# A change to a kernel

A Trainium2 kernel in raw Bass. Each change is traced through the code before it is run; then its result is given, and at the end why.

## The inputs

From the reference program:

~~~python
kernel_name = 'mk_xattn_seq_d1_seqx_r2_71ac46'
~~~

The reference program's inputs, by name, type and shape:

~~~text
x: float32 [16, 1024, 512]
ctx_1024: float32 [16, 64, 512]
mask_BxSxS2_ik1: int32 [16, 1024, 64]
L0_xattn_Wq: float32 [512, 1024]
L0_xattn_bq: float32 [1024]
L0_xattn_Wk: float32 [512, 1024]
L0_xattn_bk: float32 [1024]
L0_xattn_Wv: float32 [512, 1024]
L0_xattn_bv: float32 [1024]
L0_xattn_Wo: float32 [1024, 512]
L0_xattn_bo: float32 [512]
L0_xattn_gamma: float32 [512]
L0_xattn_beta: float32 [512]
~~~

## The kernel

This version passes the check below. Parts that the changes do not touch are left out, as marked.

~~~python
from contextlib import ExitStack
import concourse.bass as bass
from concourse import mybir
F32 = mybir.dt.float32
F16 = mybir.dt.float16
BF16 = mybir.dt.bfloat16
I32 = mybir.dt.int32
ALU = mybir.AluOpType
ACT = mybir.ActivationFunctionType
AX = mybir.AxisListType
P = 128
B, T, D = 16, 1024, 512
H, DK, NK = 16, 64, 64
HD = H * DK
# ... lines 15 to 20 stand in the diff
UB = T // TT
UNITS = GB * UB
NU = B * UB
TB = TT // P
KC = GB * NK
GT = NP * DC // 2
UT = NP * GB
QU = 4
FT = GT + UT
SBANKS, GBANKS, OBANKS, RBANKS = 2, 4, 3, 4
# ... lines 31 to 33 left out
V_SCALE, U_SCALE, P_SCALE = 32.0, 64.0, 1024.0
MASKED = -1.0e30
# ... lines 36 to 39 left out
def build(nc, xT, x, ctxT, maskT, wk, wqT, wv, wo, bk, bq, bv, bo, gamma, beta,
          sel_sum_d, sel_bc_d, part_d, eye_d, out):
    scores_d = nc.dram_tensor("scores", (NU - UB, P, NP * TT), F32, kind="Internal").ap()
    u_d = nc.dram_tensor("u_halves", (B, P, NP * 2 * D), F16, kind="Internal").ap()
    with ExitStack() as ctx:
# ... lines 45 to 51 stand in the diff
        part = sb("part", [P, 2])
        eye, minus_ones = sb("eye", [P, P]), sb("minus_ones", [1, P])
        ps_both = ctx.enter_context(nc.psum_tensor("ps_both", [P, 512], F32))
        scores_phase(nc, xT, ctxT, maskT, wk, wqT, wv, wo, bk, bq, bv, sel_bc_d, scores_d, u_d,
                     s32, sel_bc, score_max, least, key_max, early_max, neg_early,
                     ((sel_sum[:, :, :], sel_sum_d), (part[:, :], part_d), (eye[:, :], eye_d)), minus_ones,
# ... lines 58 to 69 stand in the diff
    pe.matmul(out, lhs_hi, rhs_hi, start=first, stop=False)
    pe.matmul(out, lhs_hi, rhs_lo, start=False, stop=False)
# ... lines 72 to 77 left out
def project_heads(pe, banks, w_hi, w_lo, ctx_hi, ctx_lo, ready, pairs=range(NP)):
    for p in pairs:
        o = banks[p // 4][:, (p % 4) * KC:(p % 4 + 1) * KC]
        cols = slice(p * P, (p + 1) * P)
        for c in range(DC):
            mm = split_product(pe, o, (w_hi[:, c, cols], w_lo[:, c, cols]),
                               (ctx_hi[:, c, :], ctx_lo[:, c, :]), c == 0, c == DC - 1)
        if p % 4 == 3:
            mm.then_inc(ready, 1)
def rows_of(h):
# ... lines 88 to 95 stand in the diff
        for k, (values, weights) in enumerate(((v_hi, w_hi), (v_hi, w_lo), (v_lo, w_hi))):
            for bank, (p, b) in zip(banks[two:two + 2], tiles[two:two + 2]):
                for h in range(2):
                    rows = rows_of_values(p, h)
                    mm = pe.matmul(bank[rows_of(h), :], values[rows, p, b * NK:(b + 1) * NK], weights[rows, p, :],
                                   start=(k == 0), stop=(k == 2), skip_group_check=True)
    return mm
def scores_phase(nc, xT, ctxT, maskT, wk, wqT, wv, wo, bk, bq, bv, sel_bc_d, scores_d, u_d,
                 s32, sel_bc, score_max, least, key_max, early_max, neg_early, constants, minus_ones,
                 sel_sum, ps_both):
    with ExitStack() as ctx:
        def sb(name, shape, dt=F32):
            return ctx.enter_context(nc.sbuf_tensor(name, shape, dt))
        def sem(name):
            return ctx.enter_context(nc.semaphore(name))
        def bank(name):
# ... lines 112 to 116 left out
        w32 = sb("w32", [P, 2, 1024])
        bkv = sb("bkv", [P, 2, NP])
        bq32, bq2 = sb("bq32", [P, NP]), sb("bq2", [P, NP, 2], F16)
        ctx32 = sb("ctx32", [P, DC, KC])
        ctx_hi, ctx_lo = sb("ctx_hi", [P, DC, KC], F16), sb("ctx_lo", [P, DC, KC], F16)
        kv32 = sb("kv32", [P, NP, KC])
# ... lines 123 to 133 stand in the diff
        ps_k = [bank("ps_k0"), ps_both]
        w_in = [sem(f"w_in{i}") for i in range(8)]
        staged_in = [sem(f"staged_in{i}") for i in range(2)]
        w_hi_done, w_lo_done = sem("w_hi_done"), sem("w_lo_done")
        small_in, bq_done = sem("small_in"), sem("bq_done")
        ctx_in, ctx_hi_done, ctx_lo_done = sem("ctx_in"), sem("ctx_hi_done"), sem("ctx_lo_done")
        x_in = [sem(f"x_in{i}") for i in range(2)]
        x_hi_done, x_lo_done = sem("x_hi_done"), sem("x_lo_done")
        mask_in, mask_ready = sem("mask_in"), sem("mask_ready")
        kv_summed, kv32_done, first_summed = sem("kv_summed"), sem("kv32_done"), sem("first_summed")
        kv_hi_done, kv_lo_done = sem("kv_hi_done"), sem("kv_lo_done")
        c_summed, c_parts_done, c_added, c_ready = (sem(n) for n in ("c_summed", "c_parts_done", "c_added", "c_ready"))
        f_summed, f_hi_done, f_lo_done = sem("f_summed"), sem("f_hi_done"), sem("f_lo_done")
        s_summed, s_out, s_masked = sem("s_summed"), sem("s_out"), sem("s_masked")
        least_steps, max_steps = sem("least_steps"), sem("max_steps")
        constants_in, key_max_done = sem("constants_in"), sem("key_max_done")
        early_local, early_global, early_done = sem("early_local"), sem("early_global"), sem("early_done")
        early_taken, all_seen = sem("early_taken"), sem("all_seen")
        s_stored = [sem(f"s_stored{i}") for i in range(2)]
        u_stored = [sem(f"u_stored{i}") for i in range(2)]
        weights = (wk, wqT, wv, wo)
# ... lines 155 to 171 left out
        def w_loaded(i):
            return (w_in[i], 16) if i < 8 else (staged_in[i % 2], 16 * ((i - 8) // 2 + 1))
# ... lines 174 to 180 left out
        early_folds = {3: (0, 1), 5: (2, 3)}
        FIRST_EARLY = 2
# ... lines 183 to 189 stand in the diff
        @block.sync
        def _(sp):
            def load_weight(i):
                if i >= 10:
                    sp.wait_ge(w_lo_done, i - 1)
# ... lines 195 to 202 stand in the diff
            def load_x(n, b, u):
                sp.wait_ge(x_lo_done, n + 1)
# ... lines 205 to 215 stand in the diff
                             s32[:, u % 2, :, :].rearrange("r p t -> r (p t)")).then_inc(s_stored[u % 2], 16)
# ... lines 217 to 225 stand in the diff
            for half, w in enumerate((bk, bv)):
                sp.dma_start(bkv[:, half, :], w).then_inc(small_in, 16)
            sp.dma_start(bq32[:, :], bq).then_inc(small_in, 16)
            for i in range(5):
                load_weight(i)
# ... lines 231 to 251 stand in the diff
                        load_sel()
                        for to, of in constants:
                            sp.dma_start(to, of).then_inc(constants_in, 16)
# ... lines 255 to 264 left out
            with sp.Fori(1, NG - 1) as g:
                group(g, False, False)
# ... lines 267 to 273 stand in the diff
            pe.sem_inc(s_summed, 2 * NP)
            def project_keys(g):
# ... lines 276 to 281 left out
            def project_first_keys():
                pe.wait_ge(ctx_lo_done, 1)
                for i in range(4):
# ... lines 285 to 287 left out
                    for j in range(2):
                        cols = slice((2 * i + j) * P, (2 * i + j + 1) * P)
                        for c in range(DC):
                            mm = split_product(pe, ps_k[i % 2][:, j * KC:(j + 1) * KC], (wk_hi[:, c, cols], wk_lo[:, c, cols]),
                                               (ctx_hi[:, c, :], ctx_lo[:, c, :]), c == 0, c == DC - 1)
                    mm.then_inc(first_summed, 1)
# ... lines 294 to 299 left out
            def bias(g):
                for p in range(NP):
                    for k, half in enumerate((kv_hi, kv_lo)):
                        for h in range(2):
                            mm = pe.matmul(ps_k[h][:, 2 * p:2 * p + 2], half[rows_of(h), p, :], bq2[rows_of(h), p, :],
                                           start=(k == 0), stop=(k == 1), skip_group_check=True)
                mm.then_inc(c_summed, 1)
            def fold_q(g, p, first):
# ... lines 308 to 314 left out
                for c in range(DC):
                    cols = slice(c * P, (c + 1) * P)
                    for k, (weights, keys) in enumerate(((wq_hi, kv_hi), (wq_lo, kv_hi), (wq_hi, kv_lo))):
                        for h in range(2):
                            mm = pe.matmul(tiles[h][:, cols], weights[rows_of(h), p, cols], keys[rows_of(h), p, :],
                                           start=(k == 0), stop=(k == 2), skip_group_check=True)
                mm.then_inc(f_summed, 2)
            def before_quad(g, q, first):
# ... lines 323 to 327 left out
                pe.wait_ge(f_lo_done, u_tile(g, q, 0)[0] + QU)
# ... lines 329 to 332 left out
            def scores(g, u, first, last):
                n, b = g * UNITS + u, u // UB
                pe.wait_ge(x_lo_done, n + 3)
                for p in range(NP):
                    if u == 0 and p in late_folds(first):
# ... lines 338 to 350 stand in the diff
                        project_values(g, first)
                    if p in quads(u, first):
                        fold_o(g, quads(u, first)[p])
                    if u == UNITS - 1 and not last and p in early_folds:
                        for pair in early_folds[p]:
# ... lines 356 to 385 left out
        def _(act):
# ... lines 387 to 401 left out
            def kv_out(i, half):
                if not (isinstance(i, int) and i == 0):
                    act.wait_ge(kv_lo_done, i)
                for p in range(NP):
                    if p % 4 == 0:
                        act.wait_ge(kv_summed, 2 * i + p // 4 + 1)
                    act.activation(kv32[:, p, :], ps_k[p // 4][:, (p % 4) * KC:(p % 4 + 1) * KC], ACT.Identity,
                                   bias=bkv[:, half, p:p + 1], scale=1 / (W_SCALE * CTX_SCALE)).then_inc(kv32_done, 1)
# ... lines 410 to 415 left out
            def round_kv(i, scale):
                act.wait_ge(kv32_done, NP * (i + 1))
                act.activation(kv_hi[:, :, :], kv32[:, :, :], ACT.Copy, scale=scale).then_inc(kv_hi_done, 1)
            def round_g(g, p):
                if p == 0 and not (isinstance(g, int) and g == 0):
                    act.wait_ge(s_summed, (g * UNITS + 1) * NP + EARLY)
# ... lines 422 to 441 stand in the diff
                    act.wait_ge(f_summed, g * FT + GT)
                    act.wait_ge(c_summed, g + 1)
# ... lines 444 to 446 left out
                if u == 3 and not last:
                    act.wait_ge(f_summed, g * FT + FT)
                    kv_out(2 * g + 2, 0)
                act.wait_ge(s_stored[u % 2], g * (8 * UNITS) + 16 * (u // 2 + 1))
                if u % UB == 0:
                    act.wait_ge(c_ready, 2 * g + u // UB + 1)
                for p in range(NP):
# ... lines 454 to 467 left out
                    if u == UNITS - 1 and not last and p in early_folds:
                        for pair in early_folds[p]:
                            round_g(g + 1, pair)
                    if p == NP // 2 and not (last and u == UNITS - 1):
# ... lines 472 to 479 stand in the diff
                        early_exps(p - 3)
            def early_exps(i):
                if i == 0:
                    act.wait_ge(early_done, 1)
                    act.wait_ge(s_masked, NU * NP)
# ... lines 485 to 491 left out
            act.activation(bq2[:, :, 0], bq32[:, :], ACT.Copy, scale=W_SCALE).then_inc(bq_done, 1)
# ... lines 493 to 511 left out
        def _(dve):
            dve.sem_inc(x_lo_done, 2)
            dve.sem_inc(mask_ready, 1)
            dve.sem_inc(f_lo_done, GBANKS)
            dve.sem_inc(s_masked, NP)
            dve.memset(score_max[:, :], MASKED).then_inc(max_steps, 1)
            dve.memset(tile_max[:, :], MASKED).then_inc(max_steps, 1)
            dve.memset(least[:, :], 0.0).then_inc(least_steps, 1)
            dve.memset(minus_ones[:, :], -1.0)
            dve.wait_ge(least_steps, 1)
            def split_weight(i):
                dve.wait_ge(w_hi_done, i + 1)
                hi, lo, w = weight_parts(i)
                dve.scalar_tensor_tensor(lo, w, W_SCALE, hi, ALU.mult, ALU.subtract).then_inc(w_lo_done, 1)
            def split_ctx(g):
                dve.wait_ge(ctx_hi_done, g + 1)
                dve.scalar_tensor_tensor(ctx_lo[:, :, :], ctx32[:, :, :], CTX_SCALE, ctx_hi[:, :, :],
                                         ALU.mult, ALU.subtract).then_inc(ctx_lo_done, 1)
            def split_x(g, u):
                dve.wait_ge(x_hi_done, g * UNITS + u + 1)
                dve.scalar_tensor_tensor(x_lo[:, u % 2, :, :], x32[:, u % 2, :, :], X_SCALE, x_hi[:, u % 2, :, :],
                                         ALU.mult, ALU.subtract).then_inc(x_lo_done, 1)
            def split_kv(i, scale):
                dve.wait_ge(kv_hi_done, i + 1)
                dve.scalar_tensor_tensor(kv_lo[:, :, :], kv32[:, :, :], scale, kv_hi[:, :, :],
                                         ALU.mult, ALU.subtract).then_inc(kv_lo_done, 1)
            def split_g(g, p):
# ... lines 539 to 545 stand in the diff
                for j in range(QU):
                    i, f = u_tile(g, q, j)
                    dve.wait_ge(f_hi_done, i + 1)
                    dve.scalar_tensor_tensor(u_half(q, j, 1), ps_f[f % GBANKS][:, :], U_SCALE / (W_SCALE * V_SCALE),
                                             u_half(q, j, 0), ALU.mult, ALU.subtract).then_inc(f_lo_done, 1)
            def bias(g):
# ... lines 552 to 556 left out
                for h in range(2):
                    parts = ps_k[h][:, 0:2 * NP].rearrange("r (p k) -> r p k", k=2)
                    dve.wait_ge(c_parts_done, 2 * g + h + 1)
                    dve.scalar_tensor_tensor(c_sum[:, h, :], parts[:, :, 1], 1 / (W_SCALE * K_SCALE), c_parts[:, h, :],
                                             ALU.mult, ALU.add).then_inc(c_added, 1)
# ... lines 562 to 578 stand in the diff
                dve.wait_ge(max_steps, k + 2)
# ... lines 580 to 592 stand in the diff
                            split_g(g, pair)
                        if p in (0, 2):
# ... lines 595 to 602 left out
                    if last and u == UNITS - 1 and p == 0:
                        take_early_max(n * NP)
# ... lines 605 to 611 stand in the diff
                        split_kv(2 * g + 1, V_SCALE)
                    if u == 3 and p == 1 and not last:
# ... lines 614 to 622 left out
                        split_x(g, u + 1)
                    if first and u < 3 and p in split_behind[u]:
# ... lines 625 to 632 stand in the diff
                for u in range(UNITS):
                    mask_scores(g, u, first, last)
            split_ctx(0)
            dve.wait_ge(bq_done, 1)
            dve.scalar_tensor_tensor(bq2[:, :, 1], bq32[:, :], W_SCALE, bq2[:, :, 0],
                                     ALU.mult, ALU.subtract).then_inc(bq_done, 1)
# ... lines 639 to 651 left out
            dve.wait_ge(max_steps, NU * NP + 3)
# ... lines 653 to 658 left out
def output_phase(nc, x, scores_d, u_d, bo, gamma, beta, out,
                 s32, sel_sum, sel_bc, part, eye, minus_ones, score_max, neg_max, neg_early,
                 ps_sum):
    HT = TT // 2
    with ExitStack() as ctx:
        def sb(name, shape, dt=F32):
            return ctx.enter_context(nc.sbuf_tensor(name, shape, dt))
        def sem(name):
            return ctx.enter_context(nc.semaphore(name))
        def bank(name):
            return ctx.enter_context(nc.psum_tensor(name, [P, 512], F32))
        u2 = sb("u2", [P, 2, NP, 2, D], F16)
        p_hi, p_lo = sb("p_hi", [P, 2, NP, TT], F16), sb("p_lo", [P, 2, NP, TT], F16)
        y32 = sb("y32", [P, UNITS, TB, D])
        gamma_b, beta_b, bo_b = sb("gamma_b", [P, D]), sb("beta_b", [P, D]), sb("bo_b", [P, D])
        max_one = sb("max_one", [1, 1])
        rise, tiny_first = sb("rise", [P, 1]), sb("tiny_first", [P, 1])
# ... lines 676 to 681 stand in the diff
        less_mean, minus_one = sb("less_mean", [P, TB]), sb("minus_one", [P, 1])
        r32, rest = ps_sum[:, HT:2 * HT], ps_sum[:, 0:HT]
        ps_bc = [bank(f"ps_bc{i}") for i in range(RBANKS)]
        ps_o = [bank(f"ps_o{i}") for i in range(OBANKS)]
        bo_in, affine_in, consts_done = sem("bo_in"), sem("affine_in"), sem("consts_done")
        max_turned, max_found, max_spread, max_done = (sem(n) for n in (
            "max_turned", "max_found", "max_spread", "max_done"))
        rise_done, tiny_done = sem("rise_done"), sem("tiny_done")
# ... lines 690 to 696 stand in the diff
        p_hi_done, p_lo_done = sem("p_hi_done"), sem("p_lo_done")
        o_written = sem("o_written")
        o_summed, y_added, mean_done = sem("o_summed"), sem("y_added"), sem("mean_done")
        eps_added, rstd_done, shift_done = sem("eps_added"), sem("rstd_done"), sem("shift_done")
        normed, scaled, shifted, bo_filled = sem("normed"), sem("scaled"), sem("shifted"), sem("bo_filled")
        last_centered, last_shifted = sem("last_centered"), sem("last_shifted")
        y_stored = [sem(f"y_stored{i}") for i in range(UNITS)]
# ... lines 704 to 706 left out
        def pieces(n, half):
            if by_tokens(n):
                return [(j, 2 * j, half) for j in (0, 2, 1, 3)]
            return [(j, 4 * (j % 2) + 2 * half, j // 2) for j in range(RBANKS)]
        def piece(n, i):
            return pieces(n, i // RBANKS)[i % RBANKS]
        def of_pairs(a, first, th):
# ... lines 714 to 719 stand in the diff
        def o_since(first, u, t):
            return OBANKS if first else {0: 2, 1: 4, 2: 2, 3: 4}.get(u * TB + t, OBANKS)
# ... lines 722 to 730 left out
        def scores_of(u):
            return (s32 if u % UNITS < 2 else s_more)[:, u % 2, :, :]
        def tokens(a, b, u):
            t0 = (u % UB) * TT
# ... lines 735 to 737 left out
        def _(sp):
            def load_scores(n, u):
                if not isinstance(n, int) or n >= UNITS:
                    sp.wait_ge(p_scaled, (n - UNITS + 1) * NP)
# ... lines 742 to 767 left out
            def group(g, first, last):
                for u in range(UNITS):
# ... lines 770 to 773 left out
                    if u % UB == 0 and not (last and u == UB):
                        if not (first and u == 0):
                            sp.wait_ge(o_summed, (g * UNITS + u) * TB + 2 * TB)
# ... lines 777 to 783 left out
            for t in range(TB):
                sp.wait_ge(last_shifted, t + 1)
                sp.dma_start(tokens(out, B - 1, UNITS - 1)[:, t, :], y32[:, UNITS - 1, t, :])\
                  .then_inc(y_stored[UNITS - 1], 16)
            for i in range(UNITS - 1):
                sp.wait_ge(y_stored[i], 16 + 16 * NG)
            sp.wait_ge(y_stored[UNITS - 1], 16 + 16 * (NG - 1 + TB))
        @block.tensor
        def _(pe):
            pe.sem_inc(o_summed, 2 * TB)
            pe.sem_inc(e_summed, 1)
# ... lines 795 to 804 stand in the diff
                    pe.wait_ge(r_all_done, n + 1)
# ... lines 806 to 816 stand in the diff
                more, more2 = not (last and u == UNITS - 1), not (last and u >= UNITS - 2)
                if u % UB == 0:
                    pe.wait_ge(u_in[b], 16 * g + 16)
                for k, (t, p) in enumerate(products(first, u)):
                    if p == 0:
                        pe.wait_ge(bo_filled, n * TB + t + 1)
# ... lines 823 to 831 left out
                    elif t == 0 and p == 0:
# ... lines 833 to 839 stand in the diff
                for u in range(UNITS):
                    unit(g, u, first, last)
            def write_once(o):
                pe.matmul(o[:, :], sel_bc[:, 0, 0, :], sel_bc[:, 0:2, :, :].rearrange("r p t k -> r (p t k)"),
                          start=True, stop=True).then_inc(o_written, 1)
            pe.matmul(ps_bc[0][0:1, 0:P], score_max[:, 0:1], eye[:, :], start=True, stop=True).then_inc(max_turned, 1)
# ... lines 846 to 859 left out
        def _(act):
            def exps(n, u, half):
                if not isinstance(n, int) or n >= UB:
                    act.wait_ge(s_in[u % UNITS], 4 * n - 4 * (u % UNITS) + (16 if u % UNITS >= UB else 0))
# ... lines 864 to 871 left out
            def round_p(n, s, *which):
                for i in which:
                    j, first_pair, th = piece(n, i)
# ... lines 875 to 979 left out
        def _(dve):
            dve.sem_inc(p_lo_done, RBANKS)
            dve.sem_inc(y_added, TB)
            dve.sem_inc(shift_done, TB)
            def invert(n, tiny=TINY):
                dve.wait_ge(e_summed, n + 1)
                dve.tensor_scalar(den[:, :], ps_sum[:, 0:HT], tiny, None, ALU.add).then_inc(den_done, 1)
# ... lines 987 to 992 left out
            def third_part(n, s=None):
                s = n % 2 if s is None else s
                dve.wait_ge(r_mid_done, n + 1)
                if not (isinstance(n, int) and n < 2):
                    dve.wait_ge(r_spread, (n - 1) * NP)
                dve.scalar_tensor_tensor(r_all[:, s, :], r_mid[:, :], part[:, 1:2], rest, ALU.mult, ALU.add)\
                   .then_inc(r_all_done, 1)
# ... lines 1000 to 1006 stand in the diff
                at = lambda a: of_pairs(a[:, s, :, :], first_pair, th)
                dve.tensor_tensor(at(p_lo), of_bank(j), at(p_hi), ALU.subtract).then_inc(p_lo_done, 1)
            def residual(g, u, t, first):
# ... lines 1010 to 1013 left out
                dve.wait_ge(o_summed, k + 1 + 2 * TB)
# ... lines 1015 to 1018 left out
                dve.wait_ge(y_added, k + 1 + TB)
# ... lines 1020 to 1036 left out
            def half(n, u, h, behind_first=None, behind_third=None):
# ... lines 1038 to 1096 left out
        def _(pool):
# ... lines 1098 to 1114 left out
            def affine(g, u, t):
                k = (g * UNITS + u) * TB + t + 1
                y = y32[:, u, t, :]
                pool.wait_ge(normed, k)
# ... lines 1119 to 1130 stand in the diff
def kernel(**inputs):
    import numpy as np
    import concourse.bacc as bacc
    from concourse.bass_utils import run_bass_kernel_spmd
# ... lines 1135 to 1151 stand in the diff
    heads = heads.reshape(HD)
    turned = np.roll(np.arange(B), -1)
    context = a["ctx_1024"].transpose(2, 0, 1).reshape(DC, P, B, NK)
    arrays = {
# ... lines 1156 to 1158 left out
        "maskT": a["mask_BxSxS2_ik1"].transpose(0, 2, 1)[turned],
        "wk": a["Wk"].reshape(DC, P, 4, 2 * P).transpose(2, 1, 0, 3).reshape(4, P, 2 * D),
        "wqT": a["Wq"].T.reshape(4, 2, P, D).transpose(0, 2, 1, 3).reshape(4, P, 2 * D),
        "wv": a["Wv"][:, heads].reshape(DC, P, HD),
# ... lines 1163 to 1169 stand in the diff
    aps = {}
    for name, v in arrays.items():
        arrays[name] = v = np.ascontiguousarray(v)
# ... lines 1173 to 1178 left out
~~~

## The check

Each version is built for the chip and then run in the instruction-level simulator with its race detector on. The run must end, and the outputs must be finite and agree with the reference within bounds. A version can fail by a data race, a semaphore race, a deadlock, NaN or inf, wrong values, a read of memory that it has not written, or a refusal by the build. The simulator fills memory that was never written with NaN and refuses most reads of bytes that still belong to an earlier tile.

## Change 1, to the kernel above

~~~diff
--- before.py
+++ after.py
@@ -15,6 +15,7 @@
 HK = H * NK
 DC = D // P
 NP = HD // P
+HALF = NK // 2
 GB = 2
 NG = B // GB
 TT = 512
@@ -45,7 +46,7 @@
         def sb(name, shape, dt=F32, scope=ctx):
             return scope.enter_context(nc.sbuf_tensor(name, shape, dt))
         s32 = sb("s32", [P, 2, NP, TT])
-        sel_sum, sel_bc = sb("sel_sum", [P, NP // 2, 32]), sb("sel_bc", [P, NP, 2, P], BF16)
+        sel_sum, sel_bc = sb("sel_sum", [P, 2, 32]), sb("sel_bc", [P, NP // 2, 2, P], BF16)
         least = sb("least", [P, 1])
         score_max, key_max, neg_max = sb("score_max", [P, 1]), sb("key_max", [P, 1]), sb("neg_max", [P, 1])
         early_max, neg_early = sb("early_max", [P, 1]), sb("neg_early", [P, 1])
@@ -58,12 +59,19 @@
                      sel_sum, ps_both)
         output_phase(nc, x, scores_d, u_d, bo, gamma, beta, out,
                      s32, sel_sum, sel_bc, part, eye, minus_ones, score_max, neg_max, neg_early, ps_both)
-def sum_weights(pe, bank, sel_sum, scores, i):
+def sum_weights(pe, bank, sel_sum, weights, i):
     for q in range(4):
         th, p = q // 2, 4 * (q % 2) + i
+        mm = pe.matmul(bank[32 * q:32 * q + 32, 0:TT // 2], sel_sum[:, i // 2, :],
+                       weights[:, p, th * TT // 2:(th + 1) * TT // 2],
+                       start=(i == 0), stop=(i == 3), skip_group_check=True)
+    return mm
+def sum_added(pe, bank, sel_sum, added, i):
+    for q in range(4):
+        th, f = q // 2, 2 * (q % 2) + i
         mm = pe.matmul(bank[32 * q:32 * q + 32, 0:TT // 2], sel_sum[:, i, :],
-                       scores[:, p, th * TT // 2:(th + 1) * TT // 2],
-                       start=(i == 0), stop=(i == 3), skip_group_check=True)
+                       added[:, f, th * TT // 2:(th + 1) * TT // 2],
+                       start=(i == 0), stop=(i == 1), skip_group_check=True)
     return mm
 def split_product(pe, out, lhs, rhs, first, last):
     (lhs_hi, lhs_lo), (rhs_hi, rhs_lo) = lhs, rhs
@@ -88,8 +96,10 @@
     return slice(h * DK, (h + 1) * DK)
 def rows_of_values(p, h):
     return rows_of(1 - h if p >= NP // 2 else h)
-def place(p):
-    return 2 * (p % (NP // 2)) + p // (NP // 2)
+def four(p):
+    return p // 2, 2 * (p % 2)
+def keys_of(h):
+    return slice(h * HALF, (h + 1) * HALF)
 def fold_head_outputs(pe, banks, v, w, tiles):
     (v_hi, v_lo), (w_hi, w_lo) = v, w
     for two in (0, 2):
@@ -123,11 +133,11 @@
         kv_hi, kv_lo = sb("kv_hi", [P, NP, KC], F16), sb("kv_lo", [P, NP, KC], F16)
         x32 = sb("x32", [P, 2, DC, TT])
         x_hi, x_lo = sb("x_hi", [P, 2, DC, TT], F16), sb("x_lo", [P, 2, DC, TT], F16)
-        g_hi, g_lo = sb("g_hi", [P, NP, DC, GB, P], F16), sb("g_lo", [P, NP, DC, GB, P], F16)
+        g_hi, g_lo = sb("g_hi", [P, NP // 2, DC, GB, 2, P], F16), sb("g_lo", [P, NP // 2, DC, GB, 2, P], F16)
         u_out = sb("u_out", [P, 2, GB, 2, 2, D], F16)
         c_parts, c_sum = sb("c_parts", [P, 2, NP]), sb("c_sum", [P, 2, NP])
         c_bias = sb("c_bias", [P, NP, GB])
-        mask32, mask_add = sb("mask32", [P, T], I32), sb("mask_add", [P, 2, T])
+        mask32, mask_add = sb("mask32", [P, 2, TT], I32), sb("mask_add", [P, 2, 2, TT])
         tile_max, mask_min = sb("tile_max", [P, 2]), sb("mask_min", [P, 1])
         ps_s = [bank(f"ps_s{i}") for i in range(SBANKS)]
         ps_f = [bank(f"ps_f{i}") for i in range(GBANKS)]
@@ -183,7 +193,10 @@
         def u_tile(g, q, j):
             return g * FT + GT + QU * q + j, QU * q + j
         def of_folded(g, p, h):
-            return g[:, p, :, :, h * NK:(h + 1) * NK].rearrange("r c b k -> r (c b) k")
+            f, h4 = four(p)[0], four(p)[1] + h
+            return g[:, f, :, :, :, keys_of(h4)].rearrange("r c b a k -> r (c b a) k")
+        def by_key_halves(f):
+            return f[:, :].rearrange("r (m k) -> r m k", k=HALF)
         def u_half(q, j, half):
             return u_out[:, q % 2, j // 2, j % 2, half, :]
         block = ctx.enter_context(nc.Block())
@@ -195,8 +208,7 @@
                 sp.dma_start(staging(i), chunk(i)).then_inc(w_loaded(i)[0], 16)
             def load_sel():
                 sp.wait_ge(w_lo_done, 16)
-                for i in range(2):
-                    sp.dma_start(w32[:, i, :], sel_bc_d[i]).then_inc(w_loaded(16 + i)[0], 16)
+                sp.dma_start(w32[:, 0, :], sel_bc_d).then_inc(w_loaded(16)[0], 16)
             def load_ctx(g):
                 sp.dma_start(ctx32[:, :, :], ctxT[:, :, bass.ds(g * KC, KC)].rearrange("c p k -> p c k"))\
                   .then_inc(ctx_in, 16)
@@ -205,11 +217,13 @@
                 sp.dma_start(x32[:, u % 2, :, :],
                              xT[bass.ds(b, 1), :, :, (u % 2) * TT:(u % 2 + 1) * TT]
                              .rearrange("a c p t -> p (a c) t")).then_inc(x_in[u % 2], 16)
-            def load_mask(b):
-                sp.wait_ge(mask_ready, b + 1)
-                for h in range(2):
-                    sp.dma_start(mask32[h * NK:(h + 1) * NK, :],
-                                 maskT[bass.ds(b, 1), :, :].rearrange("a k t -> (a k) t")).then_inc(mask_in, 16)
+            def load_mask(n, b, u):
+                t0 = (u % UB) * TT
+                sp.wait_ge(mask_ready, n + 1)
+                for h in range(4):
+                    sp.dma_start(mask32[keys_of(h), :, :],
+                                 maskT[bass.ds(b, 1), :, t0:t0 + TT].rearrange("a (s k) t -> (a k) s t", s=2))\
+                      .then_inc(mask_in, 16)
             def store_scores(n, u):
                 sp.wait_ge(s_masked, (n + 2) * NP)
                 sp.dma_start(scores_d[bass.ds(n, 1), :, :].rearrange("a p n -> p (a n)"),
@@ -217,9 +231,14 @@
             def store_u(g, q):
                 for b in range(GB):
                     sp.wait_ge(f_lo_done, g * FT + GT + QU * q + 2 * (b + 1) + GBANKS)
-                    sp.dma_start(u_d[bass.ds(g * GB + b, 1), :, 4 * q * D:4 * (q + 1) * D].rearrange("a p n -> p (a n)"),
-                                 u_out[:, q % 2, b, :, :, :].rearrange("r p k d -> r (p k d)"))\
-                      .then_inc(u_stored[q % 2], 16)
+                    for h in range(2):
+                        for half in range(2):
+                            f, h4 = four(q)[0], four(q)[1] + h
+                            rows = slice(h * NK + half * HALF, h * NK + (half + 1) * HALF)
+                            to = u_d[bass.ds(g * GB + b, 1), keys_of(h4), :]\
+                                .rearrange("a r (i t n) -> (a r) i t n", i=2, t=NP // 2)[:, :, 2 * f + half, :]
+                            sp.dma_start(to, u_out[rows, q % 2, b, :, :, :].rearrange("r p k d -> r p (k d)"))\
+                              .then_inc(u_stored[q % 2], 16)
             for i in range(2):
                 sp.sem_inc(s_stored[i], 16)
             load_ctx(0)
@@ -231,21 +250,20 @@
             load_x(0, 0, 0)
             for i in range(5, 8):
                 load_weight(i)
-            load_mask(0)
+            load_mask(0, 0, 0)
             load_x(1, 0, 1)
             def group(g, first, last):
                 if first:
                     load_weight(8)
                     load_weight(9)
-                load_mask(g * GB + 1)
                 if not last:
                     sp.wait_ge(ctx_lo_done, g + 1)
                     load_ctx(g + 1)
                 for u in range(UNITS):
                     if not (last and u >= UNITS - 2):
                         load_x(g * UNITS + u + 2, g * GB + (u + 2) // UB, u)
-                    if u == 2 and not last:
-                        load_mask(g * GB + 2)
+                    if not (last and u == UNITS - 1):
+                        load_mask(g * UNITS + u + 1, g * GB + (u + 1) // UB, u + 1)
                     for i in {0: range(10, 14), 1: range(14, 16)}.get(u, ()) if first else ():
                         load_weight(i)
                     if first and u == 2:
@@ -267,7 +285,7 @@
             group(NG - 1, False, True)
             for i in range(2):
                 sp.wait_ge(s_stored[i], 16 + 16 * (NU // 2 - 1))
-                sp.wait_ge(u_stored[i], 32 * (2 * NG))
+                sp.wait_ge(u_stored[i], 4 * 32 * (2 * NG))
             sp.wait_ge(constants_in, 48)
         @block.tensor
         def _(pe):
@@ -338,13 +356,13 @@
                         for pair in late_folds(first)[p]:
                             fold_q(g, pair, first)
                     if u == 0:
-                        pe.wait_ge(f_lo_done, g * FT + 2 * p + 2 + GBANKS)
+                        pe.wait_ge(f_lo_done, g * FT + 4 * (p // 2) + 4 + GBANKS)
                     pe.wait_ge(s_out, n * NP + p + 1)
                     for c in range(DC):
                         if c == DC - 1 and p in quads(u, first):
                             before_quad(g, quads(u, first)[p], first)
                         mm = split_product(pe, ps_s[p % SBANKS][:, :],
-                                           (g_hi[:, p, c, b, :], g_lo[:, p, c, b, :]),
+                                           (g_hi[:, p // 2, c, b, p % 2, :], g_lo[:, p // 2, c, b, p % 2, :]),
                                            (x_hi[:, u % 2, c, :], x_lo[:, u % 2, c, :]), c == 0, c == DC - 1)
                     mm.then_inc(s_summed, 1)
                     if first and u == 1 and p == 1:
@@ -422,20 +440,19 @@
                 for h in range(2):
                     i = 2 * p + h
                     act.wait_ge(f_summed, g * FT + i + 1)
-                    act.activation(of_folded(g_hi, p, h), ps_f[i % GBANKS][:, :].rearrange("r (c k) -> r c k", k=NK),
+                    act.activation(of_folded(g_hi, p, h), by_key_halves(ps_f[i % GBANKS]),
                                    ACT.Copy, scale=G_SCALE / (W_SCALE * K_SCALE)).then_inc(f_hi_done, 1)
             def round_u(g, q, first):
                 if not (first and q < 2):
-                    act.wait_ge(u_stored[q % 2], 32 * (2 * g + q // 2))
+                    act.wait_ge(u_stored[q % 2], 4 * 32 * (2 * g + q // 2))
                 for j in range(QU):
                     i, f = u_tile(g, q, j)
                     act.wait_ge(f_summed, i + 1)
                     act.activation(u_half(q, j, 0), ps_f[f % GBANKS][:, :], ACT.Copy,
                                    scale=U_SCALE / (W_SCALE * V_SCALE)).then_inc(f_hi_done, 1)
-            def copy_sel(i):
-                act.wait_ge(*w_loaded(16 + i))
-                act.activation(sel_bc[:, 4 * i:4 * i + 4, :, :].rearrange("r p t k -> r (p t k)"),
-                               w32[:, i, :], ACT.Copy)
+            def copy_sel():
+                act.wait_ge(*w_loaded(16))
+                act.activation(sel_bc[:, :, :, :].rearrange("r f t k -> r (f t k)"), w32[:, 0, :], ACT.Copy)
             def scores_out(g, u, first, last):
                 n = g * UNITS + u
                 def values_out():
@@ -472,8 +489,8 @@
                         round_x(g, u + 1)
                     if first and u < 3 and p in split_behind[u]:
                         split_weight(split_behind[u][p])
-                    if first and u == 3 and p in (3, 5):
-                        copy_sel(p // 4)
+                    if first and u == 3 and p == 3:
+                        copy_sel()
                     if p in quads(u, first):
                         round_u(g, quads(u, first)[p], first)
                     if last and u == UNITS - 1 and p in (3, 4, 5, 6):
@@ -539,7 +556,7 @@
                 for h in range(2):
                     i = 2 * p + h
                     dve.wait_ge(f_hi_done, g * FT + i + 1)
-                    dve.scalar_tensor_tensor(of_folded(g_lo, p, h), ps_f[i % GBANKS][:, :].rearrange("r (c k) -> r c k", k=NK),
+                    dve.scalar_tensor_tensor(of_folded(g_lo, p, h), by_key_halves(ps_f[i % GBANKS]),
                                              G_SCALE / (W_SCALE * K_SCALE), of_folded(g_hi, p, h),
                                              ALU.mult, ALU.subtract).then_inc(f_lo_done, 1)
             def split_u(g, q):
@@ -562,17 +579,21 @@
                 dve.wait_ge(c_added, 2 * g + 2)
                 bias_of(0)
             def bias_of(b):
-                for h in range(2):
-                    of_keys = dve.tensor_scalar(c_bias[rows_of(h), :, b], c_sum[rows_of(b), h, :], 1.0, None, ALU.mult)
+                for h4 in range(4):
+                    for half in range(2):
+                        rows = slice(b * NK + half * HALF, b * NK + (half + 1) * HALF)
+                        of_keys = dve.tensor_scalar(c_bias[keys_of(h4), half::2, b], c_sum[rows, h4 % 2, h4 // 2::2],
+                                                    1.0, None, ALU.mult)
                 of_keys.then_inc(c_ready, 1)
-            def mask(g, j):
-                b = g * GB + j
-                dve.wait_ge(mask_in, 32 * (b + 1))
-                dve.tensor_scalar(mask_add[:, j % GB, :], mask32[:, :], -MASKED, MASKED, ALU.mult, ALU.add)\
-                   .then_inc(mask_ready, 1)
-                dve.wait_ge(mask_ready, b + 2)
-                dve.tensor_reduce(mask_min[:, :], mask_add[:, j % GB, :], axis=AX.X, op=ALU.min).then_inc(least_steps, 1)
-                dve.wait_ge(least_steps, 2 * b + 2)
+            def mask(g, u):
+                n = g * UNITS + u
+                dve.wait_ge(mask_in, 64 * (n + 1))
+                of_both = mask_add[:, u % 2, :, :].rearrange("r a t -> r (a t)")
+                dve.tensor_scalar(of_both, mask32[:, :, :].rearrange("r a t -> r (a t)"), -MASKED, MASKED,
+                                  ALU.mult, ALU.add).then_inc(mask_ready, 1)
+                dve.wait_ge(mask_ready, n + 2)
+                dve.tensor_reduce(mask_min[:, :], of_both, axis=AX.X, op=ALU.min).then_inc(least_steps, 1)
+                dve.wait_ge(least_steps, 2 * n + 2)
                 dve.tensor_tensor(least[:, :], least[:, :], mask_min[:, :], ALU.min).then_inc(least_steps, 1)
             def raise_max(k, p):
                 dve.wait_ge(s_masked, k + NP)
@@ -580,13 +601,13 @@
                 dve.tensor_tensor(score_max[:, :], score_max[:, :], tile_max[:, (p + 1) % 2:(p + 1) % 2 + 1],
                                   ALU.max).then_inc(max_steps, 1)
             def take_early_max(k):
-                dve.wait_ge(least_steps, 2 * B + 1)
+                dve.wait_ge(least_steps, 2 * NU + 1)
                 dve.tensor_scalar(key_max[:, :], least[:, :], -1.0, MASKED, ALU.mult, ALU.add).then_inc(key_max_done, 1)
                 dve.wait_ge(key_max_done, 1)
                 dve.wait_ge(max_steps, k + 3)
                 dve.tensor_tensor(early_max[:, :], score_max[:, :], key_max[:, :], ALU.max).then_inc(early_local, 1)
             def mask_scores(g, u, first, last):
-                n, j, t0 = g * UNITS + u, u // UB, (u % UB) * TT
+                n = g * UNITS + u
                 for p in range(NP):
                     if u == 0 and first:
                         for pair in late_folds(first).get(p + 1, ()):
@@ -605,7 +626,7 @@
                     if last and u == UNITS - 1 and p == 2:
                         dve.wait_ge(early_global, 1)
                         dve.tensor_scalar(neg_early[:, :], key_max[:, :], -1.0, None, ALU.mult).then_inc(early_done, 1)
-                    dve.tensor_tensor_reduce(s32[:, u % 2, p, :], s32[:, u % 2, p, :], mask_add[:, j, t0:t0 + TT],
+                    dve.tensor_tensor_reduce(s32[:, u % 2, p, :], s32[:, u % 2, p, :], mask_add[:, u % 2, p % 2, :],
                                              1.0, MASKED, ALU.add, ALU.max, tile_max[:, p % 2:p % 2 + 1])\
                        .then_inc(s_masked, 1)
                     if u == 1 and p == (4 if first else 1):
@@ -625,8 +646,8 @@
                         split_weight(split_behind[u][p])
                     if p in quads(u, first):
                         split_u(g, quads(u, first)[p])
-                    if p == (NP // 2 + 1 if u < UNITS - 1 else 0) and u % UB == 1 and not (last and u == UNITS - 1):
-                        mask(g, (u + 1) // UB)
+                    if p == (NP // 2 + 1 if u < UNITS - 1 else 0) and not (last and u == UNITS - 1):
+                        mask(g, u + 1)
             def group(g, first, last):
                 dve.wait_ge(s_out, g * UNITS * NP + SBANKS)
                 bias_of(1)
@@ -676,6 +697,7 @@
         den = sb("den", [P, HT])
         r_hi, r_mid, r_all = sb("r_hi", [P, HT], BF16), sb("r_mid", [P, HT], BF16), sb("r_all", [P, 2, HT], BF16)
         s_more = sb("s_more", [P, 2, NP, TT])
+        e_both = sb("e_both", [P, 2, NP // 2, TT])
         stats, mean_var = sb("stats", [P, TB, 6]), sb("mean_var", [P, TB, 2])
         var_eps, rstd, shift = sb("var_eps", [P, TB]), sb("rstd", [P, TB]), sb("shift", [P, TB])
         minus_half, ln_eps = sb("minus_half", [P, 1]), sb("ln_eps", [P, 1])
@@ -690,7 +712,7 @@
         s_in = [sem(f"s_in{i}") for i in range(UNITS)]
         u_in = [sem(f"u_in{i}") for i in range(2)]
         x_in = [sem(f"xres_in{i}") for i in range(UNITS)]
-        exp_done, e_summed = sem("exp_done"), sem("e_summed")
+        exp_done, e_added, e_summed = sem("exp_done"), sem("e_added"), sem("e_summed")
         den_done, r_done, r_hi_done = sem("den_done"), sem("r_done"), sem("r_hi_done")
         rest_done, r_mid_done, r_all_done = sem("rest_done"), sem("r_mid_done"), sem("r_all_done")
         r_spread, p_scaled = sem("r_spread"), sem("p_scaled")
@@ -714,6 +736,8 @@
             return a[:, first:first + 2, th * HT:(th + 1) * HT]
         def of_bank(j):
             return ps_bc[j][:, :].rearrange("r (a t) -> r a t", a=2)
+        def of_both_tiles(j):
+            return ps_bc[j][:, HT:2 * HT].rearrange("r (a t) -> r a t", a=1).to_broadcast([P, 2, HT])
         def o_bank(first, u, t):
             k = u * TB + t
             return ps_o[1 if k == 0 and not first else (k - 1) % OBANKS]
@@ -795,10 +819,15 @@
             def sums(n, u):
                 if not (isinstance(n, int) and n == 0):
                     pe.wait_ge(r_all_done, n)
-                for i in range(4):
-                    if i % 2 == 0:
-                        pe.wait_ge(exp_done, 2 * n + i // 2 + 1)
-                    mm = sum_weights(pe, ps_sum, sel_sum, scores_of(u), i)
+                if isinstance(n, int) and n < 2:
+                    for i in range(4):
+                        if i % 2 == 0:
+                            pe.wait_ge(exp_done, 2 * n + i // 2 + 1)
+                        mm = sum_weights(pe, ps_sum, sel_sum, scores_of(u), i)
+                else:
+                    for i in range(2):
+                        pe.wait_ge(e_added, 4 * n + 2 * i - 6)
+                        mm = sum_added(pe, ps_sum, sel_sum, e_both[:, u % 2, :, :], i)
                 mm.then_inc(e_summed, 1)
             def spread(n, s, half):
                 if half == 0:
@@ -806,11 +835,10 @@
                 pe.wait_ge(p_lo_done, n * NP + half * RBANKS + RBANKS)
                 of = pieces(n, half)
                 for side_by_side in ((of[0:2], of[2:4]) if by_tokens(n) else (of,)):
-                    for k in range(2):
-                        for j, pair, th in side_by_side:
-                            rows = slice(32 * (2 * th + pair // 4), 32 * (2 * th + pair // 4) + 32)
-                            mm = pe.matmul(ps_bc[j][:, k * HT:(k + 1) * HT], sel_bc[rows, pair + k, th, :], r_all[rows, s, :],
-                                           start=True, stop=True, skip_group_check=True)
+                    for j, tile, th in side_by_side:
+                        rows = slice(32 * (2 * th + tile // 4), 32 * (2 * th + tile // 4) + 32)
+                        mm = pe.matmul(ps_bc[j][:, HT:2 * HT], sel_bc[rows, tile // 2, th, :], r_all[rows, s, :],
+                                       start=True, stop=True, skip_group_check=True)
                     mm.then_inc(r_spread, len(side_by_side))
             def unit(g, u, first, last):
                 n, s, b = g * UNITS + u, u % 2, u // UB
@@ -833,7 +861,7 @@
                         pe.wait_ge(p_lo_done, n * NP + RBANKS + NP)
                     cols = slice(t * P, (t + 1) * P)
                     mm = add_product(pe, o_bank(first, u, t)[:, :], (p_hi[:, s, p, cols], p_lo[:, s, p, cols]),
-                                     (u2[:, b, place(p), 0, :], u2[:, b, place(p), 1, :]))
+                                     (u2[:, b, p, 0, :], u2[:, b, p, 1, :]))
                     if p == NP - 1:
                         mm.then_inc(o_summed, 1)
             def group(g, first, last):
@@ -1000,7 +1028,7 @@
             def scale_p(n, u, i):
                 j, first_pair, th = piece(n, i)
                 dve.wait_ge(r_spread, n * NP + i + 1)
-                dve.tensor_tensor(of_bank(j), of_pairs(scores_of(u), first_pair, th), of_bank(j), ALU.mult).then_inc(p_scaled, 1)
+                dve.tensor_tensor(of_bank(j), of_pairs(scores_of(u), first_pair, th), of_both_tiles(j), ALU.mult).then_inc(p_scaled, 1)
             def split_p(n, s, i):
                 j, first_pair, th = piece(n, i)
                 dve.wait_ge(p_hi_done, n * NP + i + 1)
@@ -1119,12 +1147,25 @@
                 pool.tensor_tensor(y, y, gamma_b[:, :], ALU.mult).then_inc(scaled, 1)
                 pool.wait_ge(scaled, k)
                 pool.tensor_tensor(y, y, beta_b[:, :], ALU.add).then_inc(shifted, 1)
+            def add_keys(n, u, i):
+                f = (0, 2, 1, 3)[i]
+                pool.wait_ge(exp_done, 2 * n + i // 2 + 1)
+                e = scores_of(u)
+                pool.tensor_tensor(e_both[:, u % 2, f, :], e[:, 2 * f, :], e[:, 2 * f + 1, :], ALU.add).then_inc(e_added, 1)
             def group(g, last):
                 for u in range(UNITS):
+                    n = g * UNITS + u
                     for t in range(TB):
                         inv_std(g, u, t)
+                        if t < TB - 1 and not (last and u >= UNITS - 3):
+                            add_keys(n + 3, u + 3, t + 1)
+                        if t == TB - 1 and not (last and u >= UNITS - 4):
+                            add_keys(n + 4, u + 4, 0)
                         if not (last and u == UNITS - 1):
                             affine(g, u, t)
+            for i in range(TB):
+                add_keys(2, 2, i)
+            add_keys(3, 3, 0)
             with pool.Fori(0, NG - 1) as g:
                 group(g, False)
             group(NG - 1, True)
@@ -1135,17 +1176,17 @@
     a = {k.removeprefix("L0_xattn_"): np.asarray(v) for k, v in inputs.items()}
     def columns(v):
         return v.reshape(-1, P).T
-    sel_sum = np.zeros((P, NP // 2, 32), np.float32)
-    sel_bc = np.zeros((P, NP, 2, P), np.float32)
+    sel_sum = np.zeros((P, 2, 32), np.float32)
+    sel_bc = np.zeros((P, NP // 2, 2, P), np.float32)
     part = np.zeros((P, 2), np.float32)
     for k in range(COPIES):
-        for h in range(2):
-            for p in range(NP):
-                row, keys = 8 * k + 2 * (p % 4) + h, slice(h * NK, (h + 1) * NK)
-                sel_sum[keys, p % 4, row] = 1.0
+        for h in range(4):
+            for f in range(NP // 2):
+                row, keys = 8 * k + 4 * (f % 2) + h, slice(h * HALF, (h + 1) * HALF)
+                sel_sum[keys, f % 2, row] = 1.0
                 for th in range(2):
-                    q = 2 * th + p // 4
-                    sel_bc[32 * q + row, p, th, keys] = P_SCALE
+                    q = 2 * th + f // 2
+                    sel_bc[32 * q + row, f, th, keys] = P_SCALE
                     part[32 * q + row] = (-1.0 if k >= 1 else 0.0, -1.0 if k >= 2 else 0.0)
     heads = np.arange(HD).reshape(NP, 2, DK)
     heads[NP // 2:] = heads[NP // 2:, ::-1]
@@ -1163,7 +1204,7 @@
         "wo": a["Wo"][heads].reshape(4, 2, P, D).transpose(0, 2, 1, 3).reshape(4, P, 2 * D),
         "bk": columns(a["bk"]), "bq": columns(a["bq"]), "bv": columns(a["bv"][heads]),
         "bo": a["bo"], "gamma": a["gamma"], "beta": a["beta"],
-        "sel_sum": sel_sum, "sel_bc": sel_bc.reshape(P, 2, -1).transpose(1, 0, 2), "part": part,
+        "sel_sum": sel_sum, "sel_bc": sel_bc.reshape(P, -1), "part": part,
         "eye": np.eye(P, dtype=np.float32),
     }
     nc = bacc.Bacc("TRN2", target_bir_lowering=False, num_devices=1, dynamic_dma_scratch_size=1024)
~~~

### Trace

1. The diff, in order.
- Constants: `HALF` = 32.
- `sel_sum` becomes [P,2,32] and `sel_bc` [P,4,2,P].
- `sum_weights` is re-indexed, and `sum_added` is new.
- `place` goes; `four` and `keys_of` come.
- `g_hi/g_lo` become [P,4,DC,GB,2,P]. `mask32` is [P,2,TT], `mask_add` [P,2,2,TT].
- SP: `load_sel` is one DMA, `load_mask` is per unit (4 DMAs), `store_u` makes 4 DMAs per batch, and the end wait is scaled.
- PE: the `f_lo_done` threshold and the `g` index change.
- ACT: `round_g`, `round_u`, `copy_sel`.
- DVE: `split_g`, `bias_of`, `mask`, `least_steps`, mask index.
- Output phase: `e_both`, `e_added`, `of_both_tiles`, `sums`, `spread`, `scale_p`, `u2` index, Pool `add_keys`.
- Host arrays.

2. Folded layout. For pair p, `four(p)` gives f=p//2 and h4=2(p%2)+h. `of_folded` takes `g[:, f, :, :, :, keys_of(h4)]`, sizes 4,2,2,32. Steps of c, b, a are 512, 256, 128, so they merge into 16 blocks. The bank view `(m k)` has 16 blocks of 32, with column c*128+b*64+a*32+k. They agree. Score tile p reads `g_hi[:, p // 2, c, b, p % 2, :]`: four heads times 32 keys of half p%2. No columns are lost.

3. Does tile p wait for every writer? Tile 0 waits for 4+GBANKS, tile 7 for 16+GBANKS, and `f_lo_done` starts at GBANKS. Pairs 2f and 2f+1 end at count 4f+4, so the threshold is right. Could an even tile now wait for a fold issued later? `late_folds` is left out. The DVE lines `late_folds(first).get(p + 1, ())` and `if p in (0, 2)` fit folds of two pairs before tiles 1, 3 and so on, but do not prove it.

4. Overwriting g. Early pairs 0,1 are folded after tile 3 of unit 3 and write f=0 (tiles 0,1). Pairs 2,3 follow tile 5 and write f=1 (tiles 2,3). `round_g` waits `f_summed`, which a later matmul raises; the Trainium skill's TensorE page says matmuls complete in program order. Those reads are over.

5. Bias. `c_bias[keys_of(h4), half::2, b]` is [32,4], tiles 2f+half. The source `c_sum[rows, h4 % 2, h4 // 2::2]` is [32,4], pairs 2f+h4//2, starting at partition b*64+half*32. Starts are multiples of 32 and the pairing matches step 2. Only the eighth operation increments `c_ready`, on an in-order engine.

6. Mask. Partition h4*32+k, slot s holds key 32s+k; tile p reads `p % 2`. `mask_in` gains 64 per load. Unit 0 waits 64, unit 1 128, unit 31 2048. Load n waits `mask_ready` n+1, which mask(n-1) gives, so one load is outstanding. The last trip (u=3 of group 6) loads n=28, b=14, t0=0: right. `least_steps` is 1 plus 2 per unit, 65 at the end, equal to `2 * NU + 1`. That assumes the hidden lines call mask(0,0).

7. Can SP hold a mask back? Mask u+1 is issued after SP finishes unit u-1; its visible waits (among them `w_lo_done`, scores of u-1) fall before DVE's mask(u+1) inside unit u. At u=3 DVE asks at p=0; SP must have passed `load_sel`, whose 16 splits lie in units below 3. No cycle shows. Slot (u+1)%2 was last read in unit u-1 by the same DVE queue, whose `dve.wait_ge(s_masked, k + NP)` in unit u covers those reads, and the next read follows `wait_ge(mask_ready, n + 2)`.

8. `store_u`. Quad q, i=0,1 is pair q+4i: old `place` put pairs q and q+4 together. Its tile is 2((q+4i)//2)+half = 4i+2(q//2)+half, exactly `i` and `2 * f + half`. Source rows h*64+half*32 go to `keys_of(h4)`. Both shapes are [32,2,1024]. Eight DMAs give 128 per quad; round waits 128*(2g+q//2), and the end is 128*16=2048. The merge `(a r)` and the mask's `(a k)` join a size-one dim with an unmatched stride, as the existing `"a p n -> p (a n)"` does. `u2[:, b, p, ...]` matches.

9. Selector load. 4*2*128=1024 values fill `w32[:, 0, :]`; `w_loaded(16)` is `staged_in[0]` at 80, and `copy_sel` waits on it. `write_once` still has 2*2*128=512 columns. Host rows 8k+4(f%2)+h in quadrant 2th+f//2 cover 8 rows per copy, 32 rows only if there are four copies. `sum_weights` uses `i // 2` = f%2 for tile 4(q%2)+i: right.

10. Spread and scale. One matmul writes columns 256..511 of `ps_bc[j]`; the lhs index is tile//2. `r_spread` still rises by the number of banks. `scale_p` reads that half twice and writes 0..511. Does the in-place write destroy input? Copy 0 writes 0..255 while reading 256..511; copy 1 writes the element it reads. One PSUM input, one SBUF input and fp32 output in PSUM: legal, and the skill's VectorE page excludes the two-port mode with a PSUM operand. Closed.

11. `add_keys`. Pool reads and writes SBUF only. Order f=0,2,1,3; `sum_added` i=0 takes f=0,2, i=1 takes 1,3. Thresholds: n=2 gives 2,4; n=3 gives 6,8; n=31 gives 118,120. Pool makes 4+1 in front, 28 units times 4 = 112 in the loop, and 3 in the last group (u=0): 120. Counts match. `exp_done` 2n+i//2+1 covers tiles 0,1,4,5 in half 0, as `sums` had it. Reloading scores waits `p_scaled`, which follows `r_spread`, `r_all_done`, `e_summed` and `e_added`: safe.

12. Does Pool overwrite `e_both` before PE reads it? add_keys(n+4, 0) at unit n, t=3 writes the slot of n+2, with no `e_summed` wait. It is safe if sums(n+2) stands in PE's unit n before its last product, since `inv_std(g, u, 3)` should follow `o_summed`. The placing is left out; `more2` (two units ahead), the two-slot `r_all` and the special case `n < 2` point to a lead of two. Parts 1..3 of n+3 overwrite n+1, summed a unit earlier.

13. Can Pool block ACT? Pool at unit n waits for exps of n+3 and, at t=3, half 0 of n+4. Scores of n+4 may load after p_scaled of unit n, which precedes unit n's last product. ACT's exps placing is left out; if it came behind norms needing a later `inv_std`, there would be a cycle. The printed lines show none.

14. Space, output phase in KiB: s32, s_more, u2, p_hi with p_lo, and y32 are 32 each, 160; `e_both` 16, constants 6, selectors and small ones about 8. About 190, clear of 208. The first phase does not grow.

15. Every printed index, count and shape agrees. The riskiest access is Pool's write of `e_both` at `add_keys(n + 4, u + 4, 0)`, closed by `inv_std(g, u, t)` ahead of it only given a lead of two in the hidden PE lines. Next is a cycle through exps, then a race. The forecast is a pass.

Verdict before the run: it passes the check (chance of passing: 77 in 100).

### Result

The version passed the check. It also gave the right result on a Trainium2 chip.

## Why change 1 passed

A near version failed with a data race:

~~~text
RaceCondition: Single-core race (core 0)
READ(g_hi) without proper synchronization with prior op WRITE(g_hi) which is Activation instruction #21, but this READ is only synchronized with Activation instructions through #19.
Prior Instruction I-3680 : ACT Activation wait:S[f_summed]>=3 out=[dt.float16@g_hi_set+64:[[8192, 128], [128, 16], [1, 32]]] in=[dt.float32@ps_f2_set:[[512, 128], [1, 512]], 0, 0.03125, 0] func=ActivationFunctionType.Copy  update:S[f_hi_done]++1
[cut]
~~~

From that version to this one:

~~~diff
--- before.py
+++ after.py
@@ -357,5 +357,5 @@
                             fold_q(g, pair, first)
                     if u == 0:
-                        pe.wait_ge(f_lo_done, g * FT + 2 * p + 2 + GBANKS)
+                        pe.wait_ge(f_lo_done, g * FT + 4 * (p // 2) + 4 + GBANKS)
                     pe.wait_ge(s_out, n * NP + p + 1)
                     for c in range(DC):
~~~

What the near version breaks is PE's wait before it reads the folded keys. `of_folded` now puts pairs 2f and 2f+1 into one block f, each pair holding heads 2(p%2) and 2(p%2)+1 for both key halves. Score tile p reads `g_hi[:, p // 2, c, b, p % 2, :]`, four heads, so it needs both pairs written, whichever half it takes.

The passing line is `pe.wait_ge(f_lo_done, g * FT + 4 * (p // 2) + 4 + GBANKS)`. Tile 0 waits for four splits. Each split follows its ACT rounding through `f_hi_done`, so the wait orders both writers.

The near version kept `2 * p + 2`. In group 0, tile 0 then waits for two splits only, pair 0. The message's writer waits `S[f_summed]>=3`, so i=2, pair 1, h=0. Its output starts at element 64, in 16 blocks of 32 with step 128, which is `keys_of(2)`. The read was ordered only through ACT #19, the writer is #21. The reader is not named; likely it is tile 0 of unit 0. The even tiles alone change: 2p+2 and 4(p//2)+4 agree for odd p.

The rule, that a read must be ordered after every writer of its bytes, here by a wait that covers both, comes from the message and the code.

The trace in hindsight. The forecast was right. Step 3 decided it, with step 2's layout: it tested the threshold that the near version lacks and found 4f+4 for pairs 2f and 2f+1.

Recounted: `least_steps` 65, `u_stored` 2048, `e_added` 5+112+3=120, staging count 80.

Among the steps resting on left-out lines: 3 (`late_folds`), 6 (the call of mask(0,0)), 9 ("four copies", `COPIES` not printed), 12 (PE's lead of two) and 13 (ACT's order). For this build the pass settles in the simulator that none of them races, hangs or gives wrong values. Step 15 ranked `e_both` riskiest; the near run shows the `f_lo_done` wait was a real edge too.

To carry over. When a layout change makes one matmul operand gather bytes from two producers, recompute the consumer's semaphore threshold from the last of them, for even and odd tiles separately.
